# A change to a kernel

A Trainium2 kernel in raw Bass. Each change is traced through the code before it is run; then its result is given, and at the end why.

## The inputs

From the reference program:

~~~python
kernel_name = 'mk_adaln_attn_ffn_d2_seqx_r8_b4e510'
~~~

The reference program's inputs, by name, type and shape:

~~~text
x: float32 [4, 256, 256]
fside_BxSxS_0: float32 [4, 256, 256]
cond_512: float32 [4, 64]
L0_cond_w: float32 [256]
L0_cond_u: float32 [256]
L0_attn_Wq: float32 [256, 256]
L0_attn_bq: float32 [256]
L0_attn_Wk: float32 [256, 256]
L0_attn_bk: float32 [256]
L0_attn_Wv: float32 [256, 256]
L0_attn_bv: float32 [256]
L0_attn_Wo: float32 [256, 256]
L0_attn_bo: float32 [256]
L0_cond2_w: float32 [256]
L0_cond2_u: float32 [256]
L0_ffn_weight: bfloat16 [256, 256]
L1_cond_w: float32 [256]
L1_cond_u: float32 [256]
L1_attn_w_project: float32 [768, 256]
L1_attn_w_out: float32 [256, 256]
L1_cond2_w: float32 [256]
L1_cond2_u: float32 [256]
L1_ffn_wg_router: float32 [32, 256]
L1_ffn_w_gate: float32 [32, 256, 176]
L1_ffn_w_up: float32 [32, 256, 176]
L1_ffn_w_down: float32 [32, 176, 256]
L1_ffn_ws_gate: float32 [256, 352]
L1_ffn_ws_up: float32 [256, 352]
L1_ffn_ws_down: float32 [352, 256]
~~~

## The kernel

This version passes the check below. Parts that the changes do not touch are left out, as marked.

~~~python
from contextlib import ExitStack
import concourse.bass as bass
from concourse import mybir
P = 128
F32 = mybir.dt.float32
F32R = mybir.dt.float32r
BF16 = mybir.dt.bfloat16
I32 = mybir.dt.int32
U32 = mybir.dt.uint32
ACT = mybir.ActivationFunctionType
ALU = mybir.AluOpType
AX = mybir.AxisListType
B, T, C, TD = 4, 256, 256, 64
TOK = B * T
NC = C // P
NT = TOK // P
HEADS, HD = 16, 16
SLOT = 32
HPT = P // SLOT
QUADS = HEADS // HPT
CONDS = 4
HI, LO = 0, 1
PRODUCTS = ((HI, HI), (HI, LO), (LO, HI))
E, TOPK, F, FS = 32, 6, 176, 352
CAP = 2 * (TOK * TOPK // E)
CT = CAP // P
GT = T // P
GROUPS = NT // GT
ROWS = E * CAP
GU = 3 * P
FR = F - P
FH = P // 2
FST = -(-FS // P)
RINGE = 4
LEFT = C
WEIGHTS = C + 1
RW = C + 1 + E
E4M3_MAX = 448.0
V_W, V_U = 0, CONDS * NC
V_BQ, V_BK = 2 * CONDS * NC, 2 * CONDS * NC + NC
V_BO, V_BV = V_BK + NC, V_BK + 2 * NC
V_MASK = V_BV + NC
V_N = V_MASK + 2
def build(nc, A, out):
    ctx = ExitStack()
    with ctx:
        def sb(name, shape, dt=F32):
            return ctx.enter_context(nc.sbuf_tensor(name, shape, dt))
        def ps(name, shape, dt=F32):
            return ctx.enter_context(nc.psum_tensor(name, shape, dt))
        sems = {}
        def sem(name):
            if name not in sems:
                sems[name] = ctx.enter_context(nc.semaphore(name))
            return sems[name]
# ... lines 56 to 60 left out
        ratio = sb("ratio", [P, 2, NC, TOK])
# ... lines 62 to 75 left out
        decay_qg = sb("decay_qg", [P, CONDS * NC, B])
        inv_q = sb("inv_q", [P, CONDS * NC, B])
        neg_ln_q = sb("neg_ln_q", [P, CONDS * NC, B])
        den_cap = sb("den_cap", [P, CONDS * NC, B])
        inner = sb("inner", [P, T])
        decay_t = sb("decay_t", [P, 2, NC * T + 1])
        cst = sb("cst", [P, 2, NC, T])
        q_sb = sb("q_sb", [P, 2, QUADS, T])
        k_sb = sb("k_sb", [P, 2, NC, T])
        v_sb = sb("v_sb", [P, 2, T // P, HEADS, SLOT])
        bq_masked = sb("bq_masked", [P, NC, 2])
        negmax = sb("negmax", [P, 2, T // P, HPT, SLOT])
        neg_rows = sb("neg_rows", [P, 2, T])
# ... lines 89 to 94 left out
        S = ps("S", [P, HPT, 512])
        TB = ps("TB", [P, 2, 512])
        PJ = ps("PJ", [P, 512])
        OB = ps("OB", [P, 512])
# ... lines 99 to 108 left out
        y8 = sb("y8", [P, NC, TOK], BF16)
# ... lines 110 to 134 left out
        def sb_early(name, shape, dt=F32):
            return early.enter_context(nc.sbuf_tensor(name, shape, dt))
        prob = sb_early("prob", [P, 2, HPT, 3 * P])
        eu = sb_early("eu", [P, 2, 2, NC, T])
        fwd = sb_early("fwd", [P, 2, NC, T])
        both = sb_early("both", [P, 2, NC, T])
        nd = sb_early("nd", [P, 2, NC, T])
        rden = sb_early("rden", [P, 2, NC, T])
        wq = [sb_early(f"wq{l}", [P, NC, C]) for l in range(2)]
        wk = [sb_early(f"wk{l}", [P, NC, C]) for l in range(2)]
        wv = [sb_early(f"wv{l}", [P, NC, C]) for l in range(2)]
# ... lines 146 to 169 left out
        xe_rows = nc.dram_tensor("xe_rows", [ROWS, RW], F32).ap()
        odd_out = nc.dram_tensor("odd_out", [TOK, C], F32).ap()
        block = ctx.enter_context(nc.Block())
        SPL = T // P
        HALVES = ((0, slice(0, P)), (1, slice(P, 3 * P)))
        def ratio_of(L, b, u):
            r = 2 * b + u // 2
            if L and r == 2 * B - 1:
                return None
            i, bb = (0, r + 1) if r < B - 1 else (1, r - B + 1) if r < 2 * B - 1 else (2, 0)
            n = 1 + r + 2 * B * L
            return i + 2 * L, bb, n, n % 2
        Q_MIN, DEN_SCALE = 2.0 ** -33, 2.0 ** -24
        SCORING, PLACING = 13, 6
        def settle(eng, who):
            eng.sem_inc(sem(f"settled_{who}"), 1)
        def fast(ap):
            return ap.bitcast(F32R)
        def tok(b):
            return bass.ds(b * T, T)
        def flat(ap):
            return ap.rearrange("p c t -> p (c t)")
        def ratio_at(i, b):
            return ratio[:, i // 2, :, tok(b)] if i % 2 else ratio[:, 1, :, tok(B - 1)]
        def by_batch(t):
            return t[:, :, T:].rearrange("p c (b t) -> p b c t", t=T)
        def ek_of(kv, b):
            return ek[:, kv, bass.ds(b, 1), :, :].rearrange("p b c t -> p (b c t)")
        @block.sync
        def _(eng):
# ... lines 200 to 211 left out
            for n, t in (("w_router", w_router), ("ws_gu", ws_gu), ("ws_d", ws_d), ("tri", tri_b), ("ones", ones_b),
                         ("expert_of", expert_of), ("left", left)):
                eng.dma_start(t[tuple([slice(None)] * len(t.shape))], A[n]).then_inc(sem("moe_in"), 16)
            eng.wait_ge(sem("zeros_made"), 1)
            n = 4
# ... lines 217 to 253 left out
        def _(eng):
            eng.memset(v_sb[:, :, :, :, :], 0.0).then_inc(sem("v_zeroed"), 1)
            eng.memset(negmax[:, :, :, :, :], 0.0).then_inc(sem("negmax_zeroed"), 1)
            eng.memset(pick[:, :], 0.0).then_inc(sem("pick_made"), 1)
            eng.memset(ones_p[:, :, :], 0.0).then_inc(sem("ones_p_made"), 1)
            eng.wait_ge(sem("pick_made"), 1)
            eng.wait_ge(sem("ones_p_made"), 1)
            for i in range(HPT):
                eng.memset(pick[i * SLOT:i * SLOT + 1, :], 1.0).then_inc(sem("pick_made"), 1)
            eng.wait_ge(sem("pick_made"), 1 + HPT)
            for par in range(2):
                eng.memset(ones_p[:, par, par * HD:(par + 1) * HD], 1.0).then_inc(sem("ones_p_made"), 1)
            eng.memset(x8m[:, 0, :], 0.0).then_inc(sem("zeros_made"), 1)
            eng.memset(inner[:, 1:T], 1.0).then_inc(sem("inner_made"), 1)
            eng.memset(inner[:, 0:1], 0.0).then_inc(sem("inner_made"), 1)
            eng.memset(decay_t[:, :, NC * T:NC * T + 1], 0.0).then_inc(sem("inner_made"), 1)
            eng.wait_ge(sem("amax_w"), 1)
            eng.partition_all_reduce(gmax[:, 1:2], amax_w[:, :], P, bass.bass_isa.ReduceOp.max)\
               .then_inc(sem("gmax_w"), 1)
            eng.wait_ge(sem("amax_x"), B)
            eng.partition_all_reduce(amax_x[:, 1, :], amax_x[:, 0, :], P, bass.bass_isa.ReduceOp.max)\
               .then_inc(sem("gmax_x"), 1)
            for b in range(B):
                eng.wait_ge(sem("y8_made"), b + 1)
                eng.tensor_tensor(x[:, :, tok(b)], x[:, :, tok(b)], y8[:, :, tok(b)], ALU.add).then_inc(sem("x_res_8"), 1)
            eng.wait_ge(sem("slots_zeroed"), 80)
            for t in range(NT):
                eng.wait_ge(sem("weights_made"), t // GT + 1)
                eng.wait_ge(sem("slots_made"), t // GT + 1)
                eng.wait_ge(sem("x_tok_made"), t + 1)
                for k in range(TOPK):
                    eng.indirect_dma_start(xe_rows, bass.IndirectOffsetOnAxis(slot_i[:, t, k:k + 1], 0),
                                           x_tok[:, t, :], None, bounds_check=ROWS - 1, oob_is_err=False)\
                       .then_inc(sem("scattered"), 16)
            def add(e, j, g):
                eng.wait_ge(sem("y_out"), e + 1)
                if not (isinstance(e, int) and e < 2):
                    eng.wait_ge(sem(f"added_{j % 2}"), 16 * CT * (g * (RINGE // 2) + j // 2))
                settle(eng, "pool")
                for t in range(CT):
                    eng.indirect_dma_start((out, odd_out)[j % 2], bass.IndirectOffsetOnAxis(y_token[:, j, t:t + 1], 0),
                                           ye_sb[:, j % 2, t, :], None, bounds_check=TOK - 1, oob_is_err=False,
                                           compute_op=ALU.add).then_inc(sem(f"added_{j % 2}"), 16)
            eng.wait_ge(sem("base_stored"), 16 * NT)
            def group(g):
                for j in range(RINGE):
                    add(g * RINGE + j, j, g)
            group(0)
            with eng.Fori(1, E // RINGE, 1) as g:
                group(g)
            for j in range(2):
                eng.wait_ge(sem(f"added_{j}"), 16 * CT * (E // 2))
            eng.dma_start(out.rearrange("(p r) c -> p (r c)", p=P), odd_out.rearrange("(p r) c -> p (r c)", p=P),
                          max_dma_last_dim=4096, accum_op=ALU.add).then_inc(sem("merged"), 16)
        @block.scalar
        def _(eng):
            eng.wait_ge(sem("tf_sum"), 1)
            eng.activation(tf[:, :], tf[:, :], ACT.Sigmoid).then_inc(sem("tf_made"), 1)
            eng.wait_ge(sem("x_in"), 16)
            eng.activation(sig[:, :, :], x[:, :, :], ACT.Sigmoid).then_inc(sem("sig_made"), 1)
            eng.preload_act_table_set("natural_log_exp_and_others")
            eng.wait_ge(sem("vec_in"), 16)
# ... lines 316 to 319 left out
            eng.activation(ek[:, 0, 0, :, :], ek[:, 1, 0, :, :], ACT.Exp).then_inc(sem("k_exp"), 1)
            def spread_decay(i, b, n, buf):
                if not (isinstance(n, int) and n < 2):
                    eng.wait_ge(sem("backward"), 2 * (n - 1))
                for c in range(NC):
                    ins = eng.activation(decay_t[:, buf, c * T:(c + 1) * T], inner[:, :], ACT.Copy,
                                         scale=decay[:, i * NC + c, bass.ds(b, 1)])
                ins.then_inc(sem("decay_spread"), 1)
            def bonus_exp(i, b, n, buf):
                eng.wait_ge(sem("bonus_arg"), n + 1)
                for c in range(NC):
                    ins = eng.activation(eu[:, buf, 0, c, :], eu[:, buf, 1, c, :], ACT.Exp,
                                         bias=neg_ln_q[:, i * NC + c, bass.ds(b, 1)])
                ins.then_inc(sem("bonus_exp"), 1)
            def inverse(n):
                eng.wait_ge(sem("den_capped"), n + 1)
                eng.activation(rden[:, 1, :, :], rden[:, 0, :, :], ACT.Ln).then_inc(sem("den_ln"), 1)
                eng.wait_ge(sem("den_ln"), n + 1)
                eng.activation(rden[:, 1, :, :], rden[:, 1, :, :], ACT.Exp, scale=-1.0).then_inc(sem("den_inv"), 1)
            eng.wait_ge(sem("inner_made"), 3)
            eng.wait_ge(sem("decay_made"), 1)
# ... lines 341 to 344 left out
            eng.activation(den_cap[:, :, :], neg_ln_q[:, :, :], ACT.Exp, scale=-1.0).then_inc(sem("ln_q"), 1)
            eng.wait_ge(sem("ln_q_refined"), 4)
            bonus_exp(0, 0, 0, 0)
            eng.wait_ge(sem("k_capped"), 2)
            eng.activation(ek[:, 0, 1:, :, :], ek[:, 1, 1:, :, :], ACT.Exp).then_inc(sem("k_exp"), 1)
            inverse(0)
            def exps(L, v):
                eng.wait_ge(sem(f"turned_score_{L}"), v + 1)
                if v >= 2:
                    eng.wait_ge(sem(f"pv_{L}"), v - 1)
                eng.activation(prob[:, v % 2, :, :], S[:, :, 0:3 * P], ACT.Exp).then_inc(sem(f"exp_{L}"), 1)
            def neg_out(L, v):
                eng.wait_ge(sem(f"neg_mm_{L}"), v + 1)
                if v >= 2:
                    eng.wait_ge(sem(f"turned_score_{L}"), v - 1)
                eng.activation(neg_rows[:, v % 2, :], TB[:, 0, 0:T], ACT.Copy).then_inc(sem(f"neg_out_{L}"), 1)
            def totals_inverse(L, b, c):
                eng.wait_ge(sem(f"pv_{L}"), b * QUADS + 2 * c + 2)
                eng.activation(den_o[:, 0, :], TB[:, 1, 0:T], ACT.Ln).then_inc(sem("total_ln"), 1)
                eng.wait_ge(sem("total_ln"), NC * (B * L + b) + c + 1)
                eng.activation(den_o[:, 0, :], den_o[:, 0, :], ACT.Exp, scale=-1.0).then_inc(sem("total_inv"), 1)
            def o_out(L, b, c):
                eng.wait_ge(sem("o_scaled"), NC * (B * L + b) + c + 1)
                if c == 0 and b:
                    eng.wait_ge(sem(f"y_mm_{L}"), b)
                bias = vec[:, V_BV + c:V_BV + c + 1] if L == 0 else 0.0
                eng.activation(o_sb[:, c, :], o_neg[:, :], ACT.Identity, bias=bias, scale=-1.0)\
                   .then_inc(sem(f"o_out_{L}"), 1)
            def q_out(L, b):
                eng.wait_ge(sem(f"q_mm_{L}"), b + 1)
                eng.wait_ge(sem("bq_masked"), 1)
                if b >= 2:
                    eng.wait_ge(sem(f"turned_score_{L}"), QUADS * (b - 1))
                for c in range(NC):
                    for par in range(2):
                        bias = bq_masked[:, c, par:par + 1] if L == 0 else 0.0
                        ins = eng.activation(q_sb[:, b % 2, 2 * c + par, :], PJ[:, c * T:(c + 1) * T], ACT.Identity,
                                             bias=bias, scale=vec[:, V_MASK + par:V_MASK + par + 1])
                ins.then_inc(sem(f"q_out_{L}"), 1)
            def k_out(L, b):
                eng.wait_ge(sem(f"k_mm_{L}"), b + 1)
                if b >= 2:
                    eng.wait_ge(sem(f"turned_score_{L}"), QUADS * (b - 1))
                for c in range(NC):
                    bias = vec[:, V_BK + c:V_BK + c + 1] if L == 0 else 0.0
                    ins = eng.activation(k_sb[:, b % 2, c, :], PJ[:, c * T:(c + 1) * T], ACT.Identity, bias=bias)
                ins.then_inc(sem(f"k_out_{L}"), 1)
            def v_out(L, b):
                eng.wait_ge(sem(f"v_mm_{L}"), b + 1)
                eng.wait_ge(sem("v_zeroed"), 1)
                if b >= 2:
                    eng.wait_ge(sem(f"pv_{L}"), QUADS * (b - 1))
                for par in range(2):
                    ins = eng.activation(v_sb[:, b % 2, :, par::2, par * HD:(par + 1) * HD],
                                         PJ[:, :].rearrange("p (t h d) -> p t h d", t=SPL, h=HEADS)[:, :, par::2, :],
                                         ACT.Copy)
                ins.then_inc(sem(f"v_out_{L}"), 1)
            def sigmoid_x(L, b):
                eng.wait_ge(sem(f"x_res_{L}"), b + 1)
                eng.activation(sig[:, :, tok(b)], x[:, :, tok(b)], ACT.Sigmoid).then_inc(sem(f"sig_{L}"), 1)
            def attention(L):
                q_out(L, 0)
                k_out(L, 0)
                v_out(L, 0)
                neg_out(L, 0)
                for b in range(B):
                    for u in range(QUADS):
                        v = b * QUADS + u
                        ratio_now = ratio_of(L, b, u)
                        if ratio_now and u % 2 == 0:
                            i, bb, n, buf = ratio_now
                            spread_decay(i, bb, n, buf)
                            bonus_exp(i, bb, n, buf)
                        if b == 0 and u == 2:
                            q_out(L, 1)
                        if u == 0 and b:
                            totals_inverse(L, b - 1, 1)
                        if u == 2:
                            totals_inverse(L, b, 0)
                        exps(L, v)
                        if v + 1 < B * QUADS:
                            neg_out(L, v + 1)
                        if u == 0 and b:
                            o_out(L, b - 1, 1)
                        if u == 2:
                            o_out(L, b, 0)
                        if ratio_now and u % 2 == 0:
                            inverse(n)
                        if b == 0 and u == 2:
                            k_out(L, 1)
                        if 0 < b < B - 1 and u == 0:
                            q_out(L, b + 1)
                        if 0 < b < B - 1 and u == 1:
                            k_out(L, b + 1)
                        if b < B - 1 and u == 3:
                            v_out(L, b + 1)
                totals_inverse(L, B - 1, 1)
                o_out(L, B - 1, 1)
                if L == 0:
                    for done in range(B - 1):
                        sigmoid_x(L, done)
# ... lines 446 to 452 left out
            for b in range(B + 1):
                if b < B:
                    eng.wait_ge(sem("lin8_mm"), b + 1)
                    eng.activation(y8[:, :, tok(b)], S[:, b, :].rearrange("p (c t) -> p c t", c=NC), ACT.Copy,
                                   scale=scale_ab[:, 0:1]).then_inc(sem("y8_made"), 1)
                if b:
                    sigmoid_x(8, b - 1)
            eng.preload_act_table_set("natural_log_exp_and_others")
            attention(1)
            for b in range(B):
                sigmoid_x(1, b)
            for q in range(GROUPS):
                tiles = slice(q * GT, (q + 1) * GT)
                eng.wait_ge(sem("logit_made"), q + 1)
                eng.activation(score[:, tiles, :], logit[:, tiles, :], ACT.Exp).then_inc(sem("score_exp"), 1)
# ... lines 468 to 490 left out
            def y_out(e, j, g):
                eng.wait_ge(sem("down_mm"), e + 1)
                eng.wait_ge(sem("y_to"), 2 * e + 2)
                if not (isinstance(e, int) and e < 2):
                    eng.wait_ge(sem(f"added_{j % 2}"), 16 * CT * (g * (RINGE // 2) + j // 2))
                for t in range(CT):
                    src = PJ[:, t * C:(t + 1) * C] if t < 2 else OB[:, 0:C]
                    ins = eng.activation(ye_sb[:, j % 2, t, :], src, ACT.Copy, scale=y_weight[:, j, t:t + 1])
                ins.then_inc(sem("y_out"), 1)
# ... lines 500 to 509 left out
            with eng.Fori(1, E // RINGE - 1, 1) as g:
                group(g, False, False)
            group(E // RINGE - 1, False, True)
            y_out(E - 1, RINGE - 1, E // RINGE - 1)
        @block.tensor
        def _(eng):
            def project(b, w, n_out):
                for c in range(NC):
                    for k in range(NC):
                        ins = eng.matmul(PJ[:, c * T:(c + 1) * T], w[:, k, c * P:(c + 1) * P], cst[:, b % 2, k, :],
                                         start=k == 0, stop=k == NC - 1)
                ins.then_inc(sem(n_out), 1)
            def q_mm(L, b):
                if b == 0:
                    eng.wait_ge(sem(f"w{L}_in"), 64)
                    if L:
                        eng.wait_ge(sem("c_ready_1"), 1)
                    else:
                        eng.wait_ge(sem("ratio_made"), 1)
                else:
                    eng.wait_ge(sem("ratio_made"), b + 1 + 2 * B * L)
                    eng.wait_ge(sem(f"v_out_{L}"), b)
                project(b, wq[L], f"q_mm_{L}")
            def k_mm(L, b):
                eng.wait_ge(sem(f"q_out_{L}"), b + 1)
                project(b, wk[L], f"k_mm_{L}")
            def v_mm(L, b):
                eng.wait_ge(sem(f"k_out_{L}"), b + 1)
                if b >= 2:
                    eng.wait_ge(sem(f"x_res_{L}"), b - 1)
                for t in range(SPL):
                    for k in range(NC):
                        ins = eng.matmul(PJ[:, t * C:(t + 1) * C], cst[:, b % 2, k, t * P:(t + 1) * P], wv[L][:, k, :],
                                         start=k == 0, stop=k == NC - 1)
                ins.then_inc(sem(f"v_mm_{L}"), 1)
            def y_mm(L, b):
                eng.wait_ge(sem(f"o_out_{L}"), NC * (b + 1))
                if b == B - 1:
                    eng.wait_ge(sem(f"x_res_{L}"), b)
                else:
                    eng.wait_ge(sem(f"k_out_{L}" if b < B - 2 else f"v_out_{L}"), min(b + 3, B))
                for c in range(NC):
                    for k in range(NC):
                        ins = eng.matmul(PJ[:, c * T:(c + 1) * T], wo[L][:, k, c * P:(c + 1) * P], o_sb[:, k, :],
                                         start=k == 0, stop=k == NC - 1)
                ins.then_inc(sem(f"y_mm_{L}"), 1)
            def scores(L, v):
                b, u = v // QUADS, v % QUADS
                if u == 0:
                    eng.wait_ge(sem(f"k_out_{L}"), b + 1)
                if v >= 2:
                    eng.wait_ge(sem(f"exp_{L}"), v - 1)
                for i in range(HPT):
                    eng.matmul(S[:, i, 0:3 * P], ident_b[:, :], causal_b[:, 0, :], start=True, stop=False)
                for st, cols in HALVES:
                    for i in range(HPT):
                        rows = slice(i * SLOT, (i + 1) * SLOT)
                        ins = eng.matmul(S[:, i, cols], q_sb[rows, b % 2, u, st * P:(st + 1) * P],
                                         k_sb[rows, b % 2, u // 2, 0:P * (st + 1)], start=False, stop=st == 1)
                ins.then_inc(sem(f"score_{L}"), 1)
            def turned_scores(L, v):
                b, u = v // QUADS, v % QUADS
                eng.wait_ge(sem(f"max_{L}"), min(v + 2, B * QUADS))
                eng.wait_ge(sem(f"neg_out_{L}"), v + 1)
                for i in range(HPT):
                    eng.matmul(S[:, i, 0:3 * P], ident_b[:, :], causal_b[:, 1, :], start=True, stop=False)
                for kt, (q_cols, cols) in enumerate(((slice(0, T), slice(0, T)), (slice(P, T), slice(T, 3 * P)))):
                    for i in range(HPT):
                        rows = slice(i * SLOT, (i + 1) * SLOT)
                        eng.matmul(S[:, i, cols], k_sb[rows, b % 2, u // 2, kt * P:(kt + 1) * P],
                                   q_sb[rows, b % 2, u, q_cols], start=False, stop=False)
                    for i in range(HPT):
                        rows = slice(i * SLOT, (i + 1) * SLOT)
                        ins = eng.matmul(S[:, i, cols], pick[rows, :], neg_rows[rows, v % 2, q_cols], start=False,
                                         stop=kt == 1)
                ins.then_inc(sem(f"turned_score_{L}"), 1)
            def neg_mm(L, v):
                eng.wait_ge(sem(f"max_{L}"), v + 1)
                if v:
                    eng.wait_ge(sem(f"neg_out_{L}"), v)
                for st in range(T // P):
                    ins = eng.matmul(TB[:, 0, st * P:(st + 1) * P], negmax[:, v % 2, st, :, :].rearrange("p i s -> p (i s)"),
                                     ident[:, :], start=True, stop=True)
                ins.then_inc(sem(f"neg_mm_{L}"), 1)
            def pv(L, v):
                b, u = v // QUADS, v % QUADS
                c, par = u // 2, u % 2
                chunk = NC * (B * L + b) + c
                if u == 0:
                    eng.wait_ge(sem(f"v_out_{L}"), b + 1)
                if par == 0 and chunk:
                    eng.wait_ge(sem("o_scaled"), chunk)
                eng.wait_ge(sem(f"exp_{L}"), v + 1)
                for dst, w in ((OB, None), (TB[:, 1, :], ones_p)):
                    for half, q_cols, p_cols in ((0, slice(0, T), slice(0, T)), (1, slice(P, T), slice(T, 3 * P))):
                        for i in range(HPT):
                            head = HEADS // NC * c + 2 * i + par
                            lhs = ones_p[:, par, :] if w is not None else v_sb[:, b % 2, half, head, :]
                            ins = eng.matmul(dst[i * SLOT:(i + 1) * SLOT, q_cols], lhs, prob[:, v % 2, i, p_cols],
                                             start=half == 0 and par == 0, stop=half == 1 and par == 1)
                ins.then_inc(sem(f"pv_{L}"), 1)
            def attention(L):
                q_mm(L, 0)
                k_mm(L, 0)
                eng.wait_ge(sem("const_in"), 48)
                eng.wait_ge(sem("pick_made"), 1 + HPT)
                eng.wait_ge(sem("ones_p_made"), 3)
                if L:
                    eng.wait_ge(sem("y8_made"), B)
                scores(L, 0)
                v_mm(L, 0)
                neg_mm(L, 0)
                for b in range(B):
                    for u in range(QUADS):
                        v = b * QUADS + u
                        if v + 1 < B * QUADS:
                            scores(L, v + 1)
                        if v:
                            pv(L, v - 1)
                        if b == 0 and u == 2:
                            q_mm(L, 1)
                        turned_scores(L, v)
                        if v + 1 < B * QUADS:
                            neg_mm(L, v + 1)
                        if 0 < b < B - 1 and u == 0:
                            q_mm(L, b + 1)
                        if 0 < b < B - 1 and u == 1 or b == 0 and u == 2:
                            k_mm(L, b + 1)
                        if b and u == 2:
                            y_mm(L, b - 1)
                        if b < B - 1 and u == 3:
                            v_mm(L, b + 1)
                pv(L, B * QUADS - 1)
                y_mm(L, B - 1)
            attention(0)
            eng.wait_ge(sem("w8q_done"), 1)
            for b in range(B):
                eng.wait_ge(sem("x8q_done"), b + 1)
                for c in range(NC):
                    for k in range(NC):
                        ins = eng.matmul(S[:, b, c * T:(c + 1) * T], w8[:, k, c * P:(c + 1) * P], x8[:, k, tok(b)],
                                         start=k == 0, stop=k == NC - 1)
                ins.then_inc(sem("lin8_mm"), 1)
            attention(1)
# ... lines 654 to 775 left out
        def _(eng):
# ... lines 777 to 797 left out
            eng.reciprocal(inv_q[:, :, :], decay_qg[:, :, :]).then_inc(sem("inv_q"), 1)
            def bonus_arg(i, b, n, buf):
                if not (isinstance(n, int) and n < 2):
                    eng.wait_ge(sem("num_made"), n - 1)
                for c in range(NC):
                    ins = eng.tensor_scalar(eu[:, buf, 1, c, :], side[:, c, tok(b)],
                                            vec[:, V_U + i * NC + c:V_U + i * NC + c + 1], 30.0, ALU.add, ALU.min)
                ins.then_inc(sem("bonus_arg"), 1)
            def scan_forward(i, b, n, buf, kv):
                if kv == 0:
                    eng.wait_ge(sem("decay_spread"), n + 1)
                eng.tensor_tensor_scan(flat(fwd[:, kv, :, :]), decay_t[:, buf, 0:NC * T], ek_of(kv, b), 0.0,
                                       ALU.mult, ALU.add).then_inc(sem("forward"), 1)
                eng.wait_ge(sem("forward"), 2 * n + kv + 1)
                eng.tensor_tensor(fwd[:, kv, :, T - 1:T], fwd[:, kv, :, T - 1:T],
                                  inv_q[:, i * NC:(i + 1) * NC, bass.ds(b, 1)], ALU.mult).then_inc(sem("scaled"), 1)
            def scan_backward(n, buf, kv):
                eng.wait_ge(sem("scaled"), 2 * n + kv + 1)
                if kv and not (isinstance(n, int) and n == 0):
                    eng.wait_ge(sem("num_made"), n)
                eng.tensor_tensor_scan(flat(both[:, kv, :, :])[:, ::-1], decay_t[:, buf, NC * T:0:-1],
                                       flat(fwd[:, kv, :, :])[:, ::-1], 0.0,
                                       ALU.mult, ALU.add).then_inc(sem("backward"), 1)
            def denominator(i, b, n, buf):
                eng.wait_ge(sem("backward"), 2 * n + 1)
                eng.wait_ge(sem("bonus_exp"), n + 1)
                eng.tensor_tensor(nd[:, 0, :, :], both[:, 0, :, :], eu[:, buf, 0, :, :], ALU.add)\
                   .then_inc(sem("den_made"), 1)
                eng.wait_ge(sem("den_made"), n + 1)
                for c in range(NC):
                    ins = eng.tensor_scalar(rden[:, 0, c, :], nd[:, 0, c, :], den_cap[:, i * NC + c, bass.ds(b, 1)],
                                            DEN_SCALE, ALU.max, ALU.mult)
                ins.then_inc(sem("den_capped"), 1)
            def numerator(b, n, buf):
                eng.wait_ge(sem("bonus_exp"), n + 1)
                eng.tensor_tensor(eu[:, buf, 1, :, :], eu[:, buf, 0, :, :], side[:, :, tok(b)], ALU.mult)\
                   .then_inc(sem("bonus_made"), 1)
                eng.wait_ge(sem("bonus_made"), n + 1)
                eng.wait_ge(sem("backward"), 2 * n + 2)
                eng.tensor_tensor(nd[:, 1, :, :], both[:, 1, :, :], eu[:, buf, 1, :, :], ALU.add)\
                   .then_inc(sem("num_made"), 1)
            def refine(n):
                eng.wait_ge(sem("den_inv"), n + 1)
                eng.tensor_tensor(nd[:, 0, :, :], rden[:, 0, :, :], rden[:, 1, :, :], ALU.mult).then_inc(sem("newton"), 1)
                eng.wait_ge(sem("newton"), 2 * n + 1)
                eng.scalar_tensor_tensor(rden[:, 0, :, :], nd[:, 0, :, :], 2.0, rden[:, 1, :, :], ALU.subtract, ALU.mult)\
                   .then_inc(sem("newton"), 1)
            def make_ratio(i, b, n):
                eng.wait_ge(sem("newton"), 2 * n + 2)
                eng.wait_ge(sem("num_made"), n + 1)
                eng.tensor_tensor(ratio_at(i, b), rden[:, 0, :, :], nd[:, 1, :, :], ALU.mult)\
                   .then_inc(sem("ratio_made"), 1)
            def gate(b, n, sigmoid, nsig):
                eng.wait_ge(sem(sigmoid), nsig)
                eng.wait_ge(sem("newton"), 2 * n + 2)
                eng.scalar_tensor_tensor(rden[:, 1, :, :], sig[:, :, tok(b)], neg_out_tf[:, bass.ds(b, 1)],
                                         rden[:, 0, :, :], ALU.mult, ALU.mult).then_inc(sem("gated"), 1)
            def next_input(L, b, n, ngate):
                eng.wait_ge(sem("gated"), ngate)
                eng.wait_ge(sem("num_made"), n + 1)
                if b >= 2:
                    eng.wait_ge(sem(f"v_mm_{L}"), b - 1)
                eng.tensor_tensor(cst[:, b % 2, :, :], rden[:, 1, :, :], nd[:, 1, :, :], ALU.mult)\
                   .then_inc(sem("ratio_made"), 1)
            def apply(dst, i, b, done, sigmoid, nsig, nratio):
                eng.wait_ge(sem(sigmoid), nsig)
                eng.wait_ge(sem("ratio_made"), nratio)
                eng.scalar_tensor_tensor(dst, sig[:, :, tok(b)], neg_out_tf[:, bass.ds(b, 1)],
                                         ratio_at(i, b), ALU.mult, ALU.mult).then_inc(sem(done), 1)
# ... lines 867 to 871 left out
            eng.wait_ge(sem("side_rest_in"), 16)
            eng.tensor_scalar(ek[:, 1, 1:, :, :], by_batch(side), 30.0, None, ALU.min).then_inc(sem("k_capped"), 1)
            eng.wait_ge(sem("k_exp"), 1)
            scan_forward(0, 0, 0, 0, 0)
# ... lines 876 to 880 left out
            eng.wait_ge(sem("ln_q_refined"), 2)
            eng.tensor_scalar(neg_ln_q[:, :, :], neg_ln_q[:, :, :], -1.0, None, ALU.mult).then_inc(sem("ln_q_refined"), 1)
            eng.wait_ge(sem("inv_q"), 1)
            eng.tensor_scalar(den_cap[:, :, :], inv_q[:, :, :], 1e-8, None, ALU.mult).then_inc(sem("ln_q_refined"), 1)
            eng.wait_ge(sem("ln_q_refined"), 4)
            scan_backward(0, 0, 0)
# ... lines 887 to 895 left out
            eng.wait_ge(sem("k_exp"), 2)
            eng.tensor_tensor(ek[:, 1, 1:, :, :], ek[:, 0, 1:, :, :], by_batch(side), ALU.mult).then_inc(sem("ek_made"), 1)
            eng.wait_ge(sem("w8_in"), 16)
            eng.tensor_reduce(amax_w[:, :], w8raw[:, :, :], AX.XY, ALU.max, apply_absolute_value=True)\
               .then_inc(sem("amax_w"), 1)
            eng.wait_ge(sem("ek_made"), 2)
            def condition(L, b):
                apply(c_all[:, :, tok(b)], 1 + 2 * L, b, ("c8_made", "c3_made")[L], f"sig_{L}", b + 1, 2 * B * (L + 1))
                if L == 0:
                    eng.wait_ge(sem("c8_made"), b + 1)
                    eng.tensor_reduce(amax_x[:, 0, b:b + 1], c_all[:, :, tok(b)], AX.XY, ALU.max,
                                      apply_absolute_value=True).then_inc(sem("amax_x"), 1)
            def maxima(L, v):
# ... lines 909 to 915 left out
            def scale_o(L, b, c):
                chunk = NC * (B * L + b) + c
                eng.wait_ge(sem("total_inv"), chunk + 1)
                eng.tensor_tensor(den_o[:, 1, :], TB[:, 1, 0:T], den_o[:, 0, :], ALU.mult).then_inc(sem("total_refined"), 1)
                eng.wait_ge(sem("total_refined"), 2 * chunk + 1)
                eng.scalar_tensor_tensor(den_o[:, 1, :], den_o[:, 1, :], 2.0, den_o[:, 0, :], ALU.subtract, ALU.mult)\
                   .then_inc(sem("total_refined"), 1)
                eng.wait_ge(sem("total_refined"), 2 * chunk + 2)
                if chunk:
                    eng.wait_ge(sem(f"o_out_{L}"), NC * b + c) if NC * b + c else eng.wait_ge(sem("o_out_0"), NC * B)
                eng.tensor_tensor(o_neg[:, :], OB[:, 0:T], den_o[:, 1, :], ALU.mult).then_inc(sem("o_scaled"), 1)
            def residual(L, b):
                eng.wait_ge(sem(f"y_mm_{L}"), b + 1)
# ... lines 929 to 932 left out
                ins.then_inc(sem(f"x_res_{L}"), 1)
            def quantise(dst, v, m, name, count):
                eng.tensor_scalar(m.bitcast(I32), v.bitcast(I32), 0x7F800000, None, ALU.bitwise_and)\
                   .then_inc(sem(name), 1)
                eng.wait_ge(sem(name), count + 1)
                eng.tensor_scalar(m, m, 2.0 ** -6, 1.5 * 2.0 ** 20, ALU.max, ALU.mult).then_inc(sem(name), 1)
                eng.wait_ge(sem(name), count + 2)
                eng.tensor_tensor(v, v, m, ALU.add).then_inc(sem(name), 1)
                eng.wait_ge(sem(name), count + 3)
                eng.tensor_tensor(dst, v, m, ALU.subtract).then_inc(sem(name + "_done"), 1)
            def scale_of(j, gsem):
                eng.wait_ge(sem(gsem), 1)
                eng.tensor_scalar(scale8[:, j:j + 1], gmax[:, j:j + 1], 1.0 / E4M3_MAX, 1e-12, ALU.mult, ALU.max)\
                   .then_inc(sem("scale8"), 1)
                eng.wait_ge(sem("scale8"), 2 - j)
                eng.reciprocal(inv8[:, j:j + 1], scale8[:, j:j + 1]).then_inc(sem("inv8"), 1)
                eng.wait_ge(sem("inv8"), 2 - j)
            def quantise_weight():
                scale_of(1, "gmax_w")
                eng.tensor_scalar(w8f[:, :, :], w8raw[:, :, :], inv8[:, 1:2], None, ALU.mult).then_inc(sem("w8q"), 1)
                eng.wait_ge(sem("w8q"), 1)
                quantise(w8[:, :, :], w8f[:, :, :], w8m[:, :, :], "w8q", 1)
            def attention(L):
                maxima(L, 0)
                if L == 0:
                    quantise_weight()
                for b in range(B):
                    for u in range(QUADS):
                        if b * QUADS + u + 1 < B * QUADS:
                            maxima(L, b * QUADS + u + 1)
                        if u == 3 and b:
                            residual(L, b - 1)
                        ratio_now = ratio_of(L, b, u)
                        if ratio_now and u % 2 == 0:
                            i, bb, n, buf = ratio_now
                            bonus_arg(i, bb, n, buf)
                            scan_forward(i, bb, n, buf, 0)
                            scan_backward(n, buf, 0)
                        if u == 0 and b:
                            scale_o(L, b - 1, 1)
                        if u == 2:
                            scale_o(L, b, 0)
                        if ratio_now:
                            i, bb, n, buf = ratio_now
                            if u % 2 == 0:
                                denominator(i, bb, n, buf)
                            else:
                                scan_forward(i, bb, n, buf, 1)
                                scan_backward(n, buf, 1)
                                numerator(bb, n, buf)
                                refine(n)
                                if i == 2 * L and bb:
                                    gate(bb, n, *(("sig_made", 1), ("sig_8", bb + 1))[L])
                                    next_input(L, bb, n, bb + 1 if L == 0 else B + bb)
                                else:
                                    make_ratio(i, bb, n)
                scale_o(L, B - 1, 1)
                residual(L, B - 1)
                for b in range(B):
                    condition(L, b)
            attention(0)
            eng.wait_ge(sem("gmax_x"), 1)
            eng.tensor_reduce(gmax[:, 0:1], amax_x[:, 1, :], AX.X, ALU.max).then_inc(sem("gmax_all"), 1)
            scale_of(0, "gmax_all")
            eng.tensor_tensor(scale_ab[:, :], scale8[:, 0:1], scale8[:, 1:2], ALU.mult).then_inc(sem("scale_ab"), 1)
            eng.wait_ge(sem("slots_zeroed"), 80)
            for b in range(B):
                eng.wait_ge(sem("x8_scaled"), b + 1)
                quantise(x8[:, :, tok(b)], c_all[:, :, tok(b)], x8m[:, :, tok(b)], "x8q", 3 * b)
            eng.wait_ge(sem("v_mm_0"), B)
            apply(cst[:, 0, :, :], 2, 0, "c_ready_1", "sig_8", 1, 2 * B + 1)
            attention(1)
            lg = PJ[:, 0:NT * E].rearrange("p (t e) -> p t e", t=NT)
            def along(v, n):
                return v.rearrange("p (t o) -> p t o", o=1).broadcast_to([P, GT, n])
            def choose(q):
                tiles, at = range(q * GT, (q + 1) * GT), SCORING * q
# ... lines 1010 to 1015 left out
                eng.wait_ge(sem("score_exp"), q + 1)
                eng.tensor_reduce(score_sum[:, 0, g], score[:, g, :], AX.X, ALU.add).then_inc(sem("scoring"), 1)
                eng.wait_ge(sem("scoring"), at + 2)
                eng.reciprocal(score_sum[:, 1, g], score_sum[:, 0, g]).then_inc(sem("scoring"), 1)
# ... lines 1020 to 1043 left out
                eng.tensor_copy(mask_b[:, g, :], mask[:, g, :]).then_inc(sem("mask_made"), 1)
                eng.tensor_reduce(w_sum[:, 0, g], top_w[:, g, 0:TOPK], AX.X, ALU.add).then_inc(sem("scoring"), 1)
                eng.wait_ge(sem("scoring"), at + 10)
                eng.tensor_scalar(w_sum[:, 1, g], w_sum[:, 0, g], 1e-20, None, ALU.add).then_inc(sem("scoring"), 1)
                eng.wait_ge(sem("scoring"), at + 11)
                eng.reciprocal(w_sum[:, 0, g], w_sum[:, 1, g]).then_inc(sem("scoring"), 1)
# ... lines 1050 to 1142 left out
def layout(inputs):
    import numpy as np
    def chunks(w, n=NC):
        return np.ascontiguousarray(w.reshape(n, P, -1).transpose(1, 0, 2))
# ... lines 1147 to 1156 left out
    for par in range(2):
# ... lines 1158 to 1175 left out
    gate, up = f32["L1_ffn_w_gate"], f32["L1_ffn_w_up"]
# ... lines 1177 to 1186 left out
    a["expert_of"] = np.tile(np.arange(E, dtype=np.float32), (P, 1))
    return a
def kernel(**inputs):
# ... lines 1190 to 1194 left out
    args = {n[3:]: nc.dram_tensor(n, v.shape, mybir.dt.from_np(v.dtype), kind="ExternalInput").ap()
            for n, v in arrays.items()}
    out = nc.dram_tensor("out_0", (TOK, C), F32, kind="ExternalOutput").ap()
# ... lines 1198 to 1201 left out
~~~

## The check

Each version is built for the chip and then run in the instruction-level simulator with its race detector on. The run must end, and the outputs must be finite and agree with the reference within bounds. A version can fail by a data race, a semaphore race, a deadlock, NaN or inf, wrong values, a read of memory that it has not written, or a refusal by the build. The simulator fills memory that was never written with NaN and refuses most reads of bytes that still belong to an earlier tile.

## Change 1, to the kernel above

~~~diff
--- before.py
+++ after.py
@@ -79,7 +79,7 @@
         den_cap = sb("den_cap", [P, CONDS * NC, B])
         inner = sb("inner", [P, T])
         decay_t = sb("decay_t", [P, 2, NC * T + 1])
-        cst = sb("cst", [P, 2, NC, T])
+        cst = sb("cst", [P, 3, NC, T])
         q_sb = sb("q_sb", [P, 2, QUADS, T])
         k_sb = sb("k_sb", [P, 2, NC, T])
         v_sb = sb("v_sb", [P, 2, T // P, HEADS, SLOT])
@@ -174,11 +174,10 @@
         HALVES = ((0, slice(0, P)), (1, slice(P, 3 * P)))
         def ratio_of(L, b, u):
             r = 2 * b + u // 2
-            if L and r == 2 * B - 1:
-                return None
-            i, bb = (0, r + 1) if r < B - 1 else (1, r - B + 1) if r < 2 * B - 1 else (2, 0)
-            n = 1 + r + 2 * B * L
-            return i + 2 * L, bb, n, n % 2
+            n = (2, 2 * B + 3)[L] + r
+            i, bb = (((0, 2), (0, 3), (1, 0), (1, 1), (1, 2), (1, 3), (2, 0), (2, 1)),
+                     ((2, 3), (3, 0), (3, 1), (3, 2), (3, 3), None, None, None))[L][r] or (None, None)
+            return None if i is None else (i, bb, n, n % 2)
         Q_MIN, DEN_SCALE = 2.0 ** -33, 2.0 ** -24
         SCORING, PLACING = 13, 6
         def settle(eng, who):
@@ -190,7 +189,7 @@
         def flat(ap):
             return ap.rearrange("p c t -> p (c t)")
         def ratio_at(i, b):
-            return ratio[:, i // 2, :, tok(b)] if i % 2 else ratio[:, 1, :, tok(B - 1)]
+            return ratio[:, i // 2, :, tok(b if i % 2 else B - 1 - b)]
         def by_batch(t):
             return t[:, :, T:].rearrange("p c (b t) -> p b c t", t=T)
         def ek_of(kv, b):
@@ -273,9 +272,6 @@
             eng.wait_ge(sem("amax_x"), B)
             eng.partition_all_reduce(amax_x[:, 1, :], amax_x[:, 0, :], P, bass.bass_isa.ReduceOp.max)\
                .then_inc(sem("gmax_x"), 1)
-            for b in range(B):
-                eng.wait_ge(sem("y8_made"), b + 1)
-                eng.tensor_tensor(x[:, :, tok(b)], x[:, :, tok(b)], y8[:, :, tok(b)], ALU.add).then_inc(sem("x_res_8"), 1)
             eng.wait_ge(sem("slots_zeroed"), 80)
             for t in range(NT):
                 eng.wait_ge(sem("weights_made"), t // GT + 1)
@@ -348,6 +344,8 @@
             eng.wait_ge(sem("k_capped"), 2)
             eng.activation(ek[:, 0, 1:, :, :], ek[:, 1, 1:, :, :], ACT.Exp).then_inc(sem("k_exp"), 1)
             inverse(0)
+            spread_decay(0, 1, 1, 1)
+            bonus_exp(0, 1, 1, 1)
             def exps(L, v):
                 eng.wait_ge(sem(f"turned_score_{L}"), v + 1)
                 if v >= 2:
@@ -380,14 +378,17 @@
                         bias = bq_masked[:, c, par:par + 1] if L == 0 else 0.0
                         ins = eng.activation(q_sb[:, b % 2, 2 * c + par, :], PJ[:, c * T:(c + 1) * T], ACT.Identity,
                                              bias=bias, scale=vec[:, V_MASK + par:V_MASK + par + 1])
+                        if 2 * c + par < 2 * NC - 1:
+                            ins.then_inc(sem(f"q_part_{L}"), 1)
                 ins.then_inc(sem(f"q_out_{L}"), 1)
             def k_out(L, b):
+                src = OB if b == 0 else PJ
                 eng.wait_ge(sem(f"k_mm_{L}"), b + 1)
                 if b >= 2:
                     eng.wait_ge(sem(f"turned_score_{L}"), QUADS * (b - 1))
                 for c in range(NC):
                     bias = vec[:, V_BK + c:V_BK + c + 1] if L == 0 else 0.0
-                    ins = eng.activation(k_sb[:, b % 2, c, :], PJ[:, c * T:(c + 1) * T], ACT.Identity, bias=bias)
+                    ins = eng.activation(k_sb[:, b % 2, c, :], src[:, c * T:(c + 1) * T], ACT.Identity, bias=bias)
                 ins.then_inc(sem(f"k_out_{L}"), 1)
             def v_out(L, b):
                 eng.wait_ge(sem(f"v_mm_{L}"), b + 1)
@@ -403,8 +404,9 @@
                 eng.wait_ge(sem(f"x_res_{L}"), b + 1)
                 eng.activation(sig[:, :, tok(b)], x[:, :, tok(b)], ACT.Sigmoid).then_inc(sem(f"sig_{L}"), 1)
             def attention(L):
+                k_out(L, 0)
                 q_out(L, 0)
-                k_out(L, 0)
+                inverse((1, 2 * B + 2)[L])
                 v_out(L, 0)
                 neg_out(L, 0)
                 for b in range(B):
@@ -415,8 +417,6 @@
                             i, bb, n, buf = ratio_now
                             spread_decay(i, bb, n, buf)
                             bonus_exp(i, bb, n, buf)
-                        if b == 0 and u == 2:
-                            q_out(L, 1)
                         if u == 0 and b:
                             totals_inverse(L, b - 1, 1)
                         if u == 2:
@@ -430,11 +430,9 @@
                             o_out(L, b, 0)
                         if ratio_now and u % 2 == 0:
                             inverse(n)
-                        if b == 0 and u == 2:
-                            k_out(L, 1)
-                        if 0 < b < B - 1 and u == 0:
+                        if b < B - 1 and u == 0:
                             q_out(L, b + 1)
-                        if 0 < b < B - 1 and u == 1:
+                        if b < B - 1 and u == 1:
                             k_out(L, b + 1)
                         if b < B - 1 and u == 3:
                             v_out(L, b + 1)
@@ -458,6 +456,8 @@
                 if b:
                     sigmoid_x(8, b - 1)
             eng.preload_act_table_set("natural_log_exp_and_others")
+            spread_decay(2, 2, 2 * B + 2, 0)
+            bonus_exp(2, 2, 2 * B + 2, 0)
             attention(1)
             for b in range(B):
                 sigmoid_x(1, b)
@@ -513,33 +513,36 @@
             y_out(E - 1, RINGE - 1, E // RINGE - 1)
         @block.tensor
         def _(eng):
-            def project(b, w, n_out):
+            def project(dst, b, w, n_out):
                 for c in range(NC):
                     for k in range(NC):
-                        ins = eng.matmul(PJ[:, c * T:(c + 1) * T], w[:, k, c * P:(c + 1) * P], cst[:, b % 2, k, :],
+                        ins = eng.matmul(dst[:, c * T:(c + 1) * T], w[:, k, c * P:(c + 1) * P], cst[:, b % 3, k, :],
                                          start=k == 0, stop=k == NC - 1)
                 ins.then_inc(sem(n_out), 1)
+            def input_of(L, b):
+                if L and b < 2:
+                    eng.wait_ge(sem("c_ready_1"), b + 1)
+                else:
+                    eng.wait_ge(sem("ratio_made"), b + 1 + 2 * B * L)
             def q_mm(L, b):
+                input_of(L, b)
+                if b:
+                    eng.wait_ge(sem(f"v_out_{L}"), b)
+                project(PJ, b, wq[L], f"q_mm_{L}")
+            def k_mm(L, b):
                 if b == 0:
                     eng.wait_ge(sem(f"w{L}_in"), 64)
-                    if L:
-                        eng.wait_ge(sem("c_ready_1"), 1)
-                    else:
-                        eng.wait_ge(sem("ratio_made"), 1)
+                    input_of(L, b)
                 else:
-                    eng.wait_ge(sem("ratio_made"), b + 1 + 2 * B * L)
-                    eng.wait_ge(sem(f"v_out_{L}"), b)
-                project(b, wq[L], f"q_mm_{L}")
-            def k_mm(L, b):
-                eng.wait_ge(sem(f"q_out_{L}"), b + 1)
-                project(b, wk[L], f"k_mm_{L}")
+                    eng.wait_ge(sem(f"q_out_{L}"), b + 1)
+                project(OB if b == 0 else PJ, b, wk[L], f"k_mm_{L}")
             def v_mm(L, b):
-                eng.wait_ge(sem(f"k_out_{L}"), b + 1)
+                eng.wait_ge(sem(f"q_out_{L}" if b == 0 else f"k_out_{L}"), b + 1)
                 if b >= 2:
                     eng.wait_ge(sem(f"x_res_{L}"), b - 1)
                 for t in range(SPL):
                     for k in range(NC):
-                        ins = eng.matmul(PJ[:, t * C:(t + 1) * C], cst[:, b % 2, k, t * P:(t + 1) * P], wv[L][:, k, :],
+                        ins = eng.matmul(PJ[:, t * C:(t + 1) * C], cst[:, b % 3, k, t * P:(t + 1) * P], wv[L][:, k, :],
                                          start=k == 0, stop=k == NC - 1)
                 ins.then_inc(sem(f"v_mm_{L}"), 1)
             def y_mm(L, b):
@@ -557,6 +560,10 @@
                 b, u = v // QUADS, v % QUADS
                 if u == 0:
                     eng.wait_ge(sem(f"k_out_{L}"), b + 1)
+                if v == 0:
+                    eng.wait_ge(sem(f"q_part_{L}"), 1)
+                if v == 1:
+                    eng.wait_ge(sem(f"q_out_{L}"), 1)
                 if v >= 2:
                     eng.wait_ge(sem(f"exp_{L}"), v - 1)
                 for i in range(HPT):
@@ -609,8 +616,9 @@
                                              start=half == 0 and par == 0, stop=half == 1 and par == 1)
                 ins.then_inc(sem(f"pv_{L}"), 1)
             def attention(L):
-                q_mm(L, 0)
-                k_mm(L, 0)
+                if L == 0:
+                    k_mm(0, 0)
+                    q_mm(0, 0)
                 eng.wait_ge(sem("const_in"), 48)
                 eng.wait_ge(sem("pick_made"), 1 + HPT)
                 eng.wait_ge(sem("ones_p_made"), 3)
@@ -626,14 +634,12 @@
                             scores(L, v + 1)
                         if v:
                             pv(L, v - 1)
-                        if b == 0 and u == 2:
-                            q_mm(L, 1)
                         turned_scores(L, v)
                         if v + 1 < B * QUADS:
                             neg_mm(L, v + 1)
-                        if 0 < b < B - 1 and u == 0:
+                        if b < B - 1 and u == 0:
                             q_mm(L, b + 1)
-                        if 0 < b < B - 1 and u == 1 or b == 0 and u == 2:
+                        if b < B - 1 and u == 1:
                             k_mm(L, b + 1)
                         if b and u == 2:
                             y_mm(L, b - 1)
@@ -644,6 +650,9 @@
             attention(0)
             eng.wait_ge(sem("w8q_done"), 1)
             for b in range(B):
+                if b == B - 1:
+                    k_mm(1, 0)
+                    q_mm(1, 0)
                 eng.wait_ge(sem("x8q_done"), b + 1)
                 for c in range(NC):
                     for k in range(NC):
@@ -855,9 +864,9 @@
             def next_input(L, b, n, ngate):
                 eng.wait_ge(sem("gated"), ngate)
                 eng.wait_ge(sem("num_made"), n + 1)
-                if b >= 2:
-                    eng.wait_ge(sem(f"v_mm_{L}"), b - 1)
-                eng.tensor_tensor(cst[:, b % 2, :, :], rden[:, 1, :, :], nd[:, 1, :, :], ALU.mult)\
+                if b >= 3:
+                    eng.wait_ge(sem(f"v_mm_{L}"), b - 2)
+                eng.tensor_tensor(cst[:, b % 3, :, :], rden[:, 1, :, :], nd[:, 1, :, :], ALU.mult)\
                    .then_inc(sem("ratio_made"), 1)
             def apply(dst, i, b, done, sigmoid, nsig, nratio):
                 eng.wait_ge(sem(sigmoid), nsig)
@@ -899,6 +908,19 @@
             eng.tensor_reduce(amax_w[:, :], w8raw[:, :, :], AX.XY, ALU.max, apply_absolute_value=True)\
                .then_inc(sem("amax_w"), 1)
             eng.wait_ge(sem("ek_made"), 2)
+            def condition_input(L, i, b, n, ngate, sigmoid, nsig):
+                buf = n % 2
+                bonus_arg(i, b, n, buf)
+                scan_forward(i, b, n, buf, 0)
+                scan_backward(n, buf, 0)
+                denominator(i, b, n, buf)
+                scan_forward(i, b, n, buf, 1)
+                scan_backward(n, buf, 1)
+                numerator(b, n, buf)
+                refine(n)
+                gate(b, n, sigmoid, nsig)
+                next_input(L, b, n, ngate)
+            condition_input(0, 0, 1, 1, 2, "sig_made", 1)
             def condition(L, b):
                 apply(c_all[:, :, tok(b)], 1 + 2 * L, b, ("c8_made", "c3_made")[L], f"sig_{L}", b + 1, 2 * B * (L + 1))
                 if L == 0:
@@ -981,9 +1003,9 @@
                                 scan_backward(n, buf, 1)
                                 numerator(bb, n, buf)
                                 refine(n)
-                                if i == 2 * L and bb:
+                                if i == 2 * L:
                                     gate(bb, n, *(("sig_made", 1), ("sig_8", bb + 1))[L])
-                                    next_input(L, bb, n, bb + 1 if L == 0 else B + bb)
+                                    next_input(L, bb, n, bb + 1 if L == 0 else B + bb - 1)
                                 else:
                                     make_ratio(i, bb, n)
                 scale_o(L, B - 1, 1)
@@ -996,11 +1018,20 @@
             scale_of(0, "gmax_all")
             eng.tensor_tensor(scale_ab[:, :], scale8[:, 0:1], scale8[:, 1:2], ALU.mult).then_inc(sem("scale_ab"), 1)
             eng.wait_ge(sem("slots_zeroed"), 80)
+            eng.wait_ge(sem("v_mm_0"), B)
+            def residual_8(b):
+                eng.wait_ge(sem("y8_made"), b + 1)
+                eng.tensor_tensor(x[:, :, tok(b)], x[:, :, tok(b)], y8[:, :, tok(b)], ALU.add).then_inc(sem("x_res_8"), 1)
             for b in range(B):
                 eng.wait_ge(sem("x8_scaled"), b + 1)
                 quantise(x8[:, :, tok(b)], c_all[:, :, tok(b)], x8m[:, :, tok(b)], "x8q", 3 * b)
-            eng.wait_ge(sem("v_mm_0"), B)
-            apply(cst[:, 0, :, :], 2, 0, "c_ready_1", "sig_8", 1, 2 * B + 1)
+                if b:
+                    residual_8(b - 1)
+                if b >= 2:
+                    apply(cst[:, b - 2, :, :], 2, b - 2, "c_ready_1", "sig_8", b - 1, 2 * B + b - 1)
+            residual_8(B - 1)
+            condition_input(1, 2, 2, 2 * B + 2, B + 1, "sig_8", 3)
+            attention(1)
             attention(1)
             lg = PJ[:, 0:NT * E].rearrange("p (t e) -> p t e", t=NT)
             def along(v, n):
~~~

### Trace

**1. Hunks, in order.**
- `cst` goes from 2 to 3 slots, growing by NC*T*4 = 2 KiB per partition.
- `ratio_of` becomes a table. n starts at 2 (L=0) or 11 (L=1).
- `ratio_at` sends even i to `tok(B - 1 - b)`.
- Pool loses the `x += y8` loop and its `y8_made` waits and `x_res_8` increments.
- Scalar gains `spread_decay`/`bonus_exp` for n=1 and n=10, and `inverse` of 1 and 10. New semaphore `q_part_L`. `k_out` reads `OB` at b=0. The q/k order changes.
- Tensor: `project` takes a destination, `input_of` is new, `k_mm(L,0)` goes to `OB`, `scores` waits on `q_part`/`q_out`, and the L=1 first projections move into the lin8 loop.
- Vector: `next_input` uses `b % 3`; `condition_input` is new; gate counts for L=1 change; `residual_8` and `apply` enter the quantise loop; and a line `attention(1)` is added in front of the existing `attention(1)`.

**2. Ratio numbering.** Are there gaps or repeats? L=0 gives r=0..7, n=2..9. n=0 is the startup pass, n=1 is `condition_input(0, 0, 1, 1, 2, ...)`. n=10 is `condition_input(1, 2, 2, 2 * B + 2, ...)`. L=1 gives r=0..4, n=11..15. This is consecutive, and `n % 2` matches the literal buffers 1 and 0 on Scalar. `spread_decay(2,2,10,0)` waits `backward` >= 18, met by n=0..8.

**3. Input counts.** After n=9 `ratio_made` is 10. `q_mm(1,2)` waits 2+1+8 = 11, which is n=10; `q_mm(1,3)` waits 12, which is n=11, the pair (2,3). The `apply` at b=2 waits 9 (n=8, pair (2,0)), at b=3 it waits 10 (n=9, pair (2,1)). Gates: four in L=0, then `B + 1` = 5 and `B + bb - 1` = 6 for bb=3. These agree.

**4. Slots of `cst` and `ratio`.** L=0 b=3 writes slot 0 after `v_mm_0` >= 1. L=1 slots 0, 1, 2 are filled after `eng.wait_ge(sem("v_mm_0"), B)`. L=1 b=3 reuses slot 0 after `v_mm_1` >= 1. Even-i ratios (2,0) and (2,1) land in `ratio[:, 1]` at tok(3) and tok(2); the pair (3,2) overwrites tok(2) only on the same Vector queue after `apply`, whose completion `c_ready_1` precedes the L=1 projections feeding later work. No collision appears.

**5. First projections and `OB`.** `k_mm(0,0)` writes `OB`, `k_out(0,0)` reads it, and `scores(0,0)` waits `k_out` >= 1 before any `pv` writes `OB`. `scores` v=0 reads only u=0 of `q_sb`, closed by `q_part` >= 1; v=1 waits `q_out` >= 1. `v_mm(L,0)` overwrites `PJ` after `q_out` >= 1. In L=1, `k_mm(1,0)` waits `c_ready_1` >= 1, issued by Vector after its last L=0 `scale_o` and `residual`, so old `OB` and `PJ` contents have been consumed.

**6. Deadlock around lin8?** Vector at b=2 runs `residual_8(1)` needing `y8_made` 2; Tensor issues lin8 for b=0,1,2 before `k_mm(1,0)`. `apply` needs `sig_8` >= 1, which Scalar reaches after y8(1) and `x_res_8` 1. Vector at b=3 then needs `y8_made` 3, already available. `residual_8(3)` needs lin8 b=3, issued after `q_mm(1,0)`, which has its input. The chain moves. The removed Pool loop's waits reappear in `residual_8`.

**7. The added `attention(1)`.** Is the second call a repeat or a replacement? The hunk has `+            attention(1)` followed by an unchanged context line `attention(1)`; the removed lines are only the `v_mm_0` wait and the `apply`. So Vector runs the whole L=1 attention twice. Scalar and Tensor each call `attention(1)` once.

**8. Does the second call hang?** Its semaphores never reset, and its printed waits ask for the values already reached: `decay_spread` n+1, `bonus_exp` n+1, `den_inv` n+1, `total_inv` chunk+1, `y_mm_1` b+1, `sig_1` b+1. All pass at once. The body of `maxima` is partly left out, so nothing rests on it. The printed waits do not block.

**9. What the stale waits let through.** Second pass, b=0, u=0: n=11, buf=1. `scan_forward(2, 3, 11, 1, 0)` writes `fwd[:, 0]` and increments `forward`. The next line waits `forward` >= 2*11+0+1 = 23. After the first pass n ran 0..15 with two scans each, so `forward` already stands at 32. The wait is met before the new scan completes, and the `tensor_tensor` that reads and writes `fwd[:, 0, :, T - 1:T]` follows unsynchronised. The Trainium skill's Vector page says the drain does not make a same-engine read-after-write safe and that a semaphore does. `scan_backward` likewise waits `scaled` >= 23 with 32 reached. `denominator`, `refine` and `scale_o` repeat the pattern.

**10. Other engines.** The first pass ends with `condition(1, b)` raising `c3_made`, and its `residual` calls raised `x_res_1`, the semaphores by which the other engines go on. The second pass then rewrites x through `residual(1, b)`, reading `PJ`, and rewrites `c_all` through `apply`. `lg = PJ[:, 0:NT * E]` shows the router logits land in `PJ`. The logits code is left out, but no wait printed in the second pass holds for the readers of `c_all`. Bank sharing is a further hazard.

**11. Values.** Even with benign timing, the attention residual would be recomputed over x from whatever `PJ` holds, so results would differ too. That comes later than the unordered access in step 9.

**12. Forecast.** The new numbering, slots, and lin8 interleaving close. The duplicated Vector `attention(1)` does not: its waits are stale on every schedule, so dependent Vector operations and shared buffers lose their ordering. The race detector should report that before outputs can be compared. Wrong values would rank second.

Verdict before the run: it fails with a data race (chance of passing: 3 in 100).

### Result

The version failed with a data race.

~~~text
RaceCondition: Single-core race (core 0)
READ(fwd) without proper synchronization with prior op WRITE(fwd) which is DVE instruction #461, but this READ is only synchronized with DVE instructions through #450.
Prior Instruction I-5159 : DVE TensorScalarPtr wait:S[decay_spread]>=12 out=[dt.float32@fwd_set:[[1024, 128], [1, 512]]] in=[dt.float32@decay_t_set+513:[[1026, 128], [1, 512]], 0, dt.float32@ek_set+1536:[[4096, 128], [1, 512]]] op0=AluOpType.mult reverse0=False op1=AluOpType.add reverse1=False apply_transpose=False is_tensor_scalar_addr=False is_scalar_tensor_tensor=True is_tensor_tensor_scan=True negate_second_output=False  update:S[forward]++1
Current Instruction I-5161 : DVE TensorTensor wait:S[forward]>=23 out=[dt.float32@fwd_set+255:[[1024, 128], [256, 2]]] in=[dt.float32@fwd_set+255:[[1024, 128], [256, 2]], dt.float32@inv_q_set+19:[[32, 128], [4, 2]]] op=AluOpType.mult  update:S[scaled]++1
~~~

## Trying a fix

Step 9 found it. I-5159 is the second pass's `scan_forward(2, 3, 11, 1, 0)`, DVE #461; its `decay_spread` >= 12 is `n + 1`. I-5161 waits `forward` >= 23, already passed at 32, so ordering reaches only #450. A single `attention(1)` on Vector is needed.

~~~diff
--- before.py
+++ after.py
@@ -1033,5 +1033,4 @@
             condition_input(1, 2, 2, 2 * B + 2, B + 1, "sig_8", 3)
             attention(1)
-            attention(1)
             lg = PJ[:, 0:NT * E].rearrange("p (t e) -> p t e", t=NT)
             def along(v, n):
~~~

With one call, passes n=0 to 10 leave `forward` at 22, so the wait for 23 can be met only by the scan it follows. `scaled`, `newton` and `o_scaled` regain their counts too, and `x_res_1` is raised four times, as in the original. The remaining risk is a fault hidden until now in the later L=1 work, such as the third `cst` slot or the early use of `OB`; the printed counts for these agree, so a pass is likely. Chance of passing: 88 in 100.

The patched version passed the check.

The run confirms that one Vector call of `attention(1)` passes with the rest of the change in place; it was not run on a chip. The patch cures the fault, adds no wait and gives up no other part of the change. That `forward` stands at 22 after n=0 to 10, and at 32 after a full pass, rests on the n=0 second scan, likely in left-out lines 887 to 895. The hunks were tested only together.

## Why change 1 failed

The rule is the Trainium skill's, on its Vector page: the drain does not make a same-engine read after write safe; a semaphore wait does. A wait for at least a count gives that order only while the count cannot be reached without the producer. Before the change, Vector called `attention(1)` once, so the `forward` target computed from `n` needed the increment of the scan just issued.

A chip would likely give wrong values too. Beyond the stale read, Scalar issues `inverse(n)` once per n, so the second `refine` reads a `rden[:, 1]` not computed for its n.

The trace in hindsight. The forecast was right. Step 7 decided it by noting the added line beside an unchanged one, and step 9 named the pair that raced and why its wait was stale. Step 8 slips where it calls the body of `maxima` partly left out: all of it is left out. The forecast does not rest on it. Steps 10 and 11 lean on `residual` reading `PJ` and rewriting x, whose body is mostly left out. The second fault they name, x, `c_all` and values disturbed by a repeated pass, goes away with the deleted line. The patched version passes in the simulator with the parts that steps 2 to 6 examine unchanged: numbering, `cst` slots, `OB` use and the lin8 interleaving.

To carry over. When a diff adds a call just before an identical unchanged one, count the calls per engine: with ever-rising semaphores and targets computed from loop indices, a repeated block finds its waits already met and loses its ordering.
